# A change to a kernel

A Trainium2 kernel in raw Bass. Each change is traced through the code before it is run; then its result is given, and at the end why.

## The inputs

The reference program's inputs, by name, type and shape:

~~~text
x: float32 [2, 1024, 256]
ctx_1024: float32 [2, 64, 256]
mask_BxS2_bf1: bool [2, 64]
mask_SxS2_bk1: bool [1024, 64]
mask_BxSxS2_ik1: int32 [2, 1024, 64]
g_xattn: float32 [4]
g_ffn: float32 [4]
L0_xattn_Wq: float32 [256, 256]
L0_xattn_bq: float32 [256]
L0_xattn_Wk: float32 [256, 256]
L0_xattn_bk: float32 [256]
L0_xattn_Wv: float32 [256, 256]
L0_xattn_bv: float32 [256]
L0_xattn_Wo: float32 [256, 256]
L0_xattn_bo: float32 [256]
L0_xattn_gamma: float32 [256]
L0_xattn_beta: float32 [256]
L0_ffn_Wr: float32 [256, 8]
L0_ffn_br: float32 [8]
L0_ffn_W1: float32 [8, 256, 1024]
L0_ffn_b1: float32 [8, 1024]
L0_ffn_W2: float32 [8, 1024, 256]
L0_ffn_b2: float32 [8, 256]
L1_xattn_Wq: float32 [256, 256]
L1_xattn_bq: float32 [256]
L1_xattn_Wk: float32 [256, 256]
L1_xattn_bk: float32 [256]
L1_xattn_Wv: float32 [256, 256]
L1_xattn_bv: float32 [256]
L1_xattn_Wo: float32 [256, 256]
L1_xattn_bo: float32 [256]
L1_ffn_Wg: float32 [8, 256, 1024]
L1_ffn_Wu: float32 [8, 256, 1024]
L1_ffn_Wd: float32 [8, 1024, 256]
L2_xattn_Wq: float32 [256, 256]
L2_xattn_Wk: float32 [256, 256]
L2_xattn_Wv: float32 [256, 256]
L2_xattn_wq_h: float32 [256, 16]
L2_xattn_bq_h: float32 [16]
L2_xattn_wk_h: float32 [256, 16]
L2_xattn_bk_h: float32 [16]
L2_xattn_wv_h: float32 [256, 16]
L2_xattn_bv_h: float32 [16]
L2_xattn_Wo: float32 [256, 256]
L2_ffn_router_w: float32 [8, 256]
L2_ffn_w1: float32 [8, 256, 1024]
L2_ffn_b1: float32 [8, 1024]
L2_ffn_w2: float32 [8, 1024, 256]
L2_ffn_b2: float32 [8, 256]
L3_xattn_wq_kernel: float32 [256, 256]
L3_xattn_wq_bias: float32 [256]
L3_xattn_wk_kernel: float32 [256, 256]
L3_xattn_wk_bias: float32 [256]
L3_xattn_wv_kernel: float32 [256, 256]
L3_xattn_wv_bias: float32 [256]
L3_xattn_wo_kernel: float32 [256, 256]
L3_xattn_wo_bias: float32 [256]
L3_ffn_gate_w: float32 [256, 8]
L3_ffn_gate_b: float32 [8]
L3_ffn_w1: float32 [8, 256, 1024]
L3_ffn_b1: float32 [8, 1024]
L3_ffn_w2: float32 [8, 1024, 256]
L3_ffn_b2: float32 [8, 256]
~~~

## The kernel

This version passes the check below. Parts that the changes do not touch are left out, as marked.

~~~python
from contextlib import ExitStack
import numpy as np
import concourse.bass as bass
from concourse import mybir
ALU = mybir.AluOpType
ACT = mybir.ActivationFunctionType
AX = mybir.AxisListType
F32 = mybir.dt.float32
F32R = mybir.dt.float32r
BF16 = mybir.dt.bfloat16
U8 = mybir.dt.uint8
I32 = mybir.dt.int32
# ... lines 13 to 17 left out
NT = T // P
TB = NT // B
KD = D // P
GROUP = 4
GT = GROUP * P
NG = NT // GROUP
# ... lines 24 to 60 left out
def build(nc, a, out, subs):
    with ExitStack() as ctx:
# ... lines 63 to 91 left out
        ps = ctx.enter_context(nc.psum_tensor("ps", [P, 8, 512], F32))
# ... lines 93 to 199 left out
        tr_done, xt_done, xl_done = sem("tr_done"), sem("xt_done"), sem("xl_done")
        x_done, link_s, out_done = sem("x_done"), sem("link_s"), sem("out_done")
# ... lines 202 to 283 left out
        def _(sp):
# ... lines 285 to 335 left out
            def load_wat(n):
                if n > 0:
                    before = max(l for l in range(n) if f"attn{l}" in N)
                    sp.wait_ge(x_done, NT * (N[f"attn{before}"] + 1))
# ... lines 340 to 348 left out
            def load_vectors(layer):
                if layer == 3 and "attn1" in N:
                    sp.wait_ge(x_done, NT * (N["attn1"] + 1))
# ... lines 352 to 412 left out
            for g in range(NG):
                sp.wait_ge(x_done, NT * (len(subs) - 1) + (g + 1) * GROUP)
# ... lines 415 to 417 left out
        def _(pool):
# ... lines 419 to 425 left out
            pool.affine_select(out=ident[:, :], in_=ident[:, :], compare_op=ALU.not_equal, fill=1.0,
                               base=0, pattern=[[-1, P]], channel_multiplier=1).then_inc(const_done, 1)
            pool.affine_select(out=hmask[:, :], in_=hmask[:, :], compare_op=ALU.is_ge, fill=0.0,
                               base=0, pattern=[[-HD, HC]], channel_multiplier=1).then_inc(const_done, 1)
            pool.wait_ge(const_done, 8)
            pool.affine_select(out=hmask[:, :], in_=hmask[:, :], compare_op=ALU.is_ge, fill=0.0,
# ... lines 432 to 445 left out
            pool.affine_select(out=tri[:, :], in_=tri[:, :], compare_op=ALU.is_ge, fill=0.0,
# ... lines 447 to 604 left out
        def _(pe):
# ... lines 606 to 608 left out
            def fill(bank, count):
                for _ in range(count):
                    pe.matmul(ps[:, bank, 0:2 * P], filler[:, 0:P], filler, start=True, stop=True)
# ... lines 612 to 625 left out
            def turn_group(n, g):
                banks = TURN_BANK[n][g % 2]
                pe.wait_ge(ln_done, NT * n + GROUP * (g + 1))
                if g >= 2:
                    pe.wait_ge(xt_done, NG * n + g - 1)
                for t in range(GROUP):
                    for k in range(KD):
                        last = pe.transpose(ps[:, banks[k], t * P:(t + 1) * P],
                                            lnx[:, g * GROUP + t, k * P:(k + 1) * P], ident[:, :])
                last.then_inc(tr_done, 1)
# ... lines 636 to 651 left out
            def logits_step(layer, n, g):
# ... lines 653 to 655 left out
                if g == NG - 1:
                    fill(3 if n == 1 else 7, 6)
# ... lines 658 to 663 left out
            fill(6, 28)
            def attn0():
# ... lines 666 to 678 left out
                    blk = slice(s * GT, (s + 1) * GT)
                    for c in range(KD):
                        for k in range(KD):
                            last = mm(ps[:, c, :], wat[:, 0, k, c * P:(c + 1) * P], xT[:, k, blk], k == 0, k == KD - 1)
                    last.then_inc(a0_q, 1)
                def numerator(s):
                    b = s * B // NG
                    pe.wait_ge(a0_add, s + 1)
                    for c in range(KD):
                        for k in range(KD):
                            last = mm(ps[:, 2 + c, :], kv0[:, 1 - b, k, c * P:(c + 1) * P], q_pos[:, s % 2, k, :], k == 0, k == KD - 1)
                    last.then_inc(a0_num, 1)
                def project(s):
                    pe.wait_ge(a0_o, s + 1)
                    if s > 0:
                        pe.wait_ge(a0_res, GROUP * s)
                    for t in range(GROUP):
                        o = ps[:, 4 + t // 2, (t % 2) * D:(t % 2 + 1) * D]
                        for c in range(KD):
                            last = mm(o, q_o[:, c, t * P:(t + 1) * P], wat[:, 3, c, :], c == 0, c == KD - 1)
                    last.then_inc(a0_proj, 1)
                turn(0)
                turn(1)
                fill(7, 8)
                pe.wait_ge(in_wat, 64)
                query(0)
                pe.wait_ge(ctxT_done, 1)
                for i in (0, 1):
                    for k in range(KD):
                        last = mm(ps[:, 6, i * D:(i + 1) * D], ctxT[:, k, :], wat[:, 1 + i, k, :], k == 0, k == KD - 1)
                last.then_inc(a0_kv, 1)
                turn(2)
                turn(3)
                fill(7, 10)
                query(1)
                pe.wait_ge(a0_k, 2)
                for b in range(B):
                    r = slice(b * S2, (b + 1) * S2)
                    for k in range(KD):
                        mm(ps[:, 7 - b, k * D:(k + 1) * D], k0[r, k * P:(k + 1) * P], v0[r, :], True, True)
                pe.wait_ge(xt_done, NG)
                for b in range(B):
                    r = slice(b * S2, (b + 1) * S2)
                    for k in range(KD):
                        last = mm(ps[:, 4 + b, k:k + 1], k0[r, k * P:(k + 1) * P], ones[r, :], True, True)
                last.then_inc(a0_num, 1)
                pe.wait_ge(in_bias, bias_at[0])
                pe.wait_ge(a0_kvcopy, 2)
                for s in range(NG):
                    numerator(s)
                    if s + 2 < NG:
                        query(s + 2)
                    fill(7, A0_FILLS[s])
                    project(s)
                for g in range(NG):
                    if g >= 2:
                        fill(3, 20)
                    turn_group(1, g)
                    if g > 0:
                        logits_step(0, 1, g - 1)
                logits_step(0, 1, NG - 1)
            attn0()
            def mha(layer, m, n):
                name = f"ffn{layer - 1}"
                pe.wait_ge(in_wat, 64 * WAT[layer])
                pe.wait_ge(m_tab, 6 * (m + 1))
                for c in range(KD):
                    for k in range(KD):
                        mm(ps[:, 4, c * P:(c + 1) * P], wat[:, 1, k, c * P:(c + 1) * P], ctxT[:, k, :], k == 0, k == KD - 1)
                for b in range(B):
# ... lines 749 to 761 stand in the diff
                        pe.wait_ge(m_min, base + i)
                    for c in range(KD):
                        for k in range(KD):
                            last = mm(ps[:, 0, c * P:(c + 1) * P], wat[:, 0, k, c * P:(c + 1) * P], xT[:, k, bass.ts(i, P)], k == 0, k == KD - 1)
                    last.then_inc(m_q, 1)
                def scores(i, first=False):
                    pe.wait_ge(m_qt, 2 * (base + i + 1))
                    if not first:
                        pe.wait_ge(m_min, base + i)
                    for c in range(KD):
                        for r in range(STRIPS):
                            d = slice(r * SP_ROWS, (r + 1) * SP_ROWS)
                            last = mm(ps[:, r, D + c * P:D + (c + 1) * P], qt[d, 0, c, :],
                                      kblk[d, i // TB, c, r * SP_HEADS:(r + 1) * SP_HEADS, :], True, True)
                            if c == KD - 1:
                                last.then_inc(m_s, 1)
                def turn_probs(i, j):
                    pe.wait_ge(m_exp, base + i + 1)
                    for q in range(PAIRS):
                        last = pe.transpose(ps[:, 4 + q // 4, (q % 4) * P:(q % 4 + 1) * P], sc[:, j, 2 * q:2 * q + 2, :], ident[:, :])
                    last.then_inc(m_ptr, 1)
                def values(i):
                    pe.wait_ge(m_pt, 2 * (base + i + 1))
                    for c in range(KD):
                        for w, at in ((vblk[:, i // TB, c * (PAIRS // KD):(c + 1) * (PAIRS // KD), :], 0), (None, D)):
                            for j in range(PAIRS // KD):
                                q = j // SP_PAIRS * (KD * SP_PAIRS) + c * SP_PAIRS + j % SP_PAIRS
                                rows = slice(j * VC, (j + 1) * VC)
                                last = mm(ps[rows, 6, at + c * P:at + (c + 1) * P], hones[:, :, :] if w is None else w[:, j, :], pt[:, q, :], True, True)
                    last.then_inc(m_av, 1)
                def output(i):
                    pe.wait_ge(m_ot, base + i + 1)
                    if n > 0 or not isinstance(i, int) or i > 0:
                        pe.wait_ge(x_done, NT * n + i)
                    for c in range(KD):
                        last = mm(ps[:, 7, 0:D], ot[:, c, :], wat[:, 3, c, :], c == 0, c == KD - 1)
                    last.then_inc(m_proj, 1)
                def step(i, j, first=False, ahead=True):
                    if ahead:
                        query(i + 2)
                    else:
                        pe.wait_ge(m_min, base + NT)
                        fill(0, 6)
                    turn_probs(i, j)
                    if not ahead:
                        fill(0, 6)
                    if ahead:
                        scores(i + 2)
                    if not first:
                        output(i - 1)
# ... lines 812 to 824 stand in the diff
                step(NT - 2, 0, ahead=False)
                step(NT - 1, 1, ahead=False)
                fill(0, 6)
                output(NT - 1)
                fill(0, 26)
            def ffn1(n):
                turn_norm(n, wide=True)
                GA, GB, GC, UA, UB, UC = range(6)
                BANK = {1: (GA, UA), 6: (GA, UA), 7: (GA, UA), 4: (GA, UA), 2: (GB, UB), 5: (GC, UC), 3: (GC, UC)}
                def product(m, i, z, tp, fresh):
                    w_op, x_op = PRODUCTS[i]
                    o, w = ps[:, BANK[i][m], :], W_OPS[w_op]
                    w_hi, w_lo = pair_up[z][0][:, w, m, :], pair_up[z][1][:, w, m, :]
                    x_hi, x_lo = x_operand(0, x_op, tp), x_operand(1, x_op, tp)
                    pe.matmul(o, w_hi, x_hi, start=fresh, stop=False, skip_group_check=True)
                    pe.matmul(o, w_hi, x_lo, start=False, stop=False, skip_group_check=True)
                    pe.matmul(o, w_lo, x_hi, start=False, stop=True, skip_group_check=True).then_inc(p_early if m == 0 and i in (2, 5) else p_up, 1)
                def down(z, j, i):
                    for d in range(KD):
                        o, w = ps[:, 6 + d, :], slice(d * P, (d + 1) * P)
                        mm(o, pair_down[z][0][:, i, w], h_hi[:, 2 * i + j, :], i == 0, False)
                        mm(o, pair_down[z][0][:, i, w], h_lo[:, 2 * i + j, :], False, False)
                        last = mm(o, pair_down[z][1][:, i, w], h_hi[:, 2 * i + j, :], False, i == 1)
                    return last
                def early(z, tp, fresh_x=False):
                    for i, op in ((2, "21"), (5, "T1")):
                        if fresh_x:
                            pe.wait_ge(p_xlo, 7 * tp + X_OPS[op] + 1)
                        product(0, i, z, tp, True)
                def group(u, z, tp, first=False, fresh_x=False, fresh_next=False, end=False):
                    G = 2 * u + tp
                    before = 1 - z if tp == 0 else z
                    def need_x(op):
                        if fresh_x:
                            pe.wait_ge(p_xlo, 7 * tp + X_OPS[op] + 1)
                    if first:
                        pe.wait_ge(xt_done, NG * n + 3)
                    else:
                        pe.wait_ge(p_lo, 4 * G - 2)
                    product(1, 2, z, tp, True)
                    if first:
                        fill(UC, 24)
                    need_x("11")
                    if not first:
                        pe.wait_ge(p_act, 4 * G)
                    product(0, 1, z, tp, True)
                    need_x("22")
                    pe.wait_ge(p_copy, 6 * G + COPY["g5"])
                    product(0, 3, z, tp, False)
                    if not first:
                        pe.wait_ge(p_lo, 4 * G - 1)
                    product(1, 5, z, tp, True)
                    need_x("T2")
                    pe.wait_ge(p_sum, 6 * G + SUM["g11"])
                    product(0, 6, z, tp, False)
                    if not first:
                        pe.wait_ge(p_lo, 4 * G)
                    product(1, 1, z, tp, True)
                    if not first:
                        pe.wait_ge(p_wdown, u + tp)
                        if fresh_x:
                            pe.wait_ge(xt_done, NG * (n + 1))
                        else:
                            pe.wait_ge(p_y, 2 * (G - 1))
                        for i in range(2):
                            last = down(before, 0, i)
                        last.then_inc(p_down, 1)
                    if first:
                        pe.wait_ge(xt_done, NG * (n + 1))
                        fill(7, 40)
                    pe.wait_ge(p_copy, 6 * G + COPY["u5"])
# ... lines 896 to 952 left out
                pe.wait_ge(x_done, NT * n + GROUP)
                for i in range(3 * GROUP, NT):
                    back(i, BACK[i // 2], i % 2)
            def moe(layer, n):
# ... lines 957 to 960 left out
                fill(7, 24 if TOPK[layer] == 1 else 42)
# ... lines 962 to 971 left out
                fill(7, {0: 44, 2: 28, 3: 42}[layer])
# ... lines 973 to 981 left out
                fill(4, 44)
# ... lines 983 to 1039 left out
                fill(4, 10)
# ... lines 1041 to 1057 left out
            def attn2(n):
# ... lines 1059 to 1074 left out
                pe.wait_ge(x_done, NT * n - 2)
                fill(0, 24)
# ... lines 1077 to 1092 left out
                def scores(h):
                    pe.wait_ge(a2_qc, 2 * (h + 1))
                    pe.wait_ge(a2_kvb, 3)
                    for t in range(TB):
                        i = h * TB + t
                        last = mm(ps[:, A2_S[h], t * S2:(t + 1) * S2], qhT[:, i * P:(i + 1) * P], khT[:, h, :], True, True)
                    last.then_inc(a2_s, 1)
# ... lines 1100 to 1118 left out
                scores(0)
                query(2)
                query(3)
                fill(3, 6)
                turn_probs(0)
                scores(1)
                values(0)
                fill(0, 6)
                for i in range(NT + 1):
# ... lines 1128 to 1136 left out
                    if i > 0:
                        pe.wait_ge(a2_ot, i)
                        if i > 2:
                            pe.wait_ge(x_done, NT * n + i - 2)
# ... lines 1141 to 1143 left out
                fill(7, 40)
# ... lines 1145 to 1153 left out
        def _(act):
# ... lines 1155 to 1168 left out
            def group_rstd(j, g):
                four = slice(g * GROUP, (g + 1) * GROUP)
                act.wait_ge(var_done, GROUP * (j + 1))
                act.activation(st_std[:, four], mv[:, four, 1], ACT.Ln, bias=eps[:, :]).then_inc(std_ln, 1)
                act.wait_ge(std_ln, j + 1)
                act.activation(st_rstd[:, four], st_std[:, four], ACT.Exp, scale=-0.5).then_inc(std_done, 1)
            def norm_rstd(n, g):
                group_rstd(norm_no(n, g), g)
            def norm_tiles(k, a, b):
                for i in range(a, b):
                    act.wait_ge(nmr_done, (NG - 1) * k + i // GROUP + 1)
                    act.activation(lnx[:, i, :], xs[:, i, :], ACT.Identity, bias=nmr[:, i:i + 1], scale=st_rstd[:, i:i + 1]).then_inc(ln_done, 1)
            def copy_logits(layer, n, g):
                act.wait_ge(r_lt, NG * MOE.index(layer) + g + 1)
                act.activation(logit_rows[:, g, :], ps[:, 5 if g % 2 == 0 else 4 if n == 1 else 6, g * P:(g + 1) * P], ACT.Copy).then_inc(r_lc, 1)
            def attn0():
                def copy(g):
                    act.wait_ge(tr_done, g + 1)
                    act.activation(xT[:, :, g * GT:(g + 1) * GT], ps[:, 2 + g % 2 * 2:4 + g % 2 * 2, :], ACT.Copy).then_inc(xt_done, 1)
                def features(s):
                    act.wait_ge(a0_q, s + 1)
                    for c in range(KD):
                        act.activation(q_neg[:, s % 2, c, :], ps[:, c, :], ACT.Relu, bias=nbcol0[:, c:c + 1], scale=-1.0).then_inc(a0_r, 1)
                    for c in range(KD):
                        act.activation(q_pos[:, s % 2, c, :], ps[:, c, :], ACT.Relu, bias=bcol0[:, c:c + 1]).then_inc(a0_r, 1)
                    act.wait_ge(a0_r, 5 * s + 2)
                    act.activation(q_neg[:, s % 2, :, :], q_neg[:, s % 2, :, :], ACT.Exp, scale=-1.0).then_inc(a0_r, 1)
                def denominator(s):
                    b = s * B // NG
                    act.wait_ge(a0_add, s + 1)
                    if s > 1:
                        act.wait_ge(a0_o, s - 1)
                    for c in range(KD):
                        act.activation(q_den[:, s % 2, c, :], q_pos[:, s % 2, c, :], ACT.Identity, bias=tiny[:, :],
                                       scale=ksum0[:, b, c:c + 1]).then_inc(a0_den, 1)
                    act.wait_ge(a0_den, 4 * s + 2)
                    act.activation(q_inv[:, s % 2, :, :], q_den[:, s % 2, :, :], ACT.Ln).then_inc(a0_den, 1)
                    act.wait_ge(a0_den, 4 * s + 3)
                    act.activation(q_inv[:, s % 2, :, :], q_inv[:, s % 2, :, :], ACT.Exp, scale=-1.0).then_inc(a0_den, 1)
                act.preload_act_table_set("natural_log_exp_and_others")
                group_rstd(0, 0)
                group_rstd(1, 1)
                copy(0)
                group_rstd(2, 2)
                copy(1)
                act.wait_ge(a0_beta, 1)
                group_rstd(3, 3)
                features(0)
                act.wait_ge(a0_kmin, 1)
                act.activation(k0_min[:, :], k0_min[:, :], ACT.Exp).then_inc(a0_kexp, 1)
                copy(2)
                copy(3)
                features(1)
                act.wait_ge(a0_kvcopy, 2)
                denominator(0)
                for s in range(NG):
                    if s + 2 < NG:
                        features(s + 2)
                    if s + 1 < NG:
                        denominator(s + 1)
                    if s > 0:
                        norm_rstd(1, s - 1)
                    group_rstd(NG + 2 * s, s)
                    if s > 0:
                        norm_tiles(0, GROUP * (s - 1), GROUP * s)
                copy_group(1, 0)
                copy_group(1, 1)
            attn0()
            def mha(layer, m, n):
                act.wait_ge(m_kv, m + 1)
# ... lines 1239 to 1246 stand in the diff
                    for c in range(KD):
                        act.activation(qt[:, 0, c, :], ps[:, 0, c * P:(c + 1) * P], ACT.Identity, bias=bcol[:, c:c + 1]).then_inc(m_qt, 1)
                def exps(i, j):
                    act.wait_ge(m_sub, base + i + 1)
                    act.activation(sc[:, j, :, :], sc[:, j, :, :], ACT.Exp).then_inc(m_exp, 1)
                def probs(i):
                    act.wait_ge(m_ptr, base + i + 1)
                    for half in range(2):
                        act.activation(pt[:, half * 4:(half + 1) * 4, :], ps[:, 4 + half, :].rearrange("p (q t) -> p q t", q=4),
                                       ACT.Copy).then_inc(m_pt, 1)
                def inverse(i):
                    act.wait_ge(m_av, base + i + 1)
                    act.activation(rden[:, :, :], ps[:, 6, D:2 * D].rearrange("p (c t) -> p c t", c=KD), ACT.Ln).then_inc(m_ln, 1)
                    act.wait_ge(m_ln, base + i + 1)
                    act.activation(rden[:, :, :], rden[:, :, :], ACT.Exp, scale=-1.0).then_inc(m_rs, 1)
                def step(i, j, queries=True, more=True):
                    if queries:
                        query(i + 2)
                    probs(i)
# ... lines 1266 to 1274 stand in the diff
                exps(0, 0)
                step(0, 0)
                with act.Fori(1, NT - 4, 2) as i:
                    step(i, 1)
                    step(i + 1, 0)
                step(NT - 3, 1)
                step(NT - 2, 0, queries=False)
                step(NT - 1, 1, queries=False, more=False)
                if layer == 1:
                    for g in range(NG):
                        norm_rstd(n + 1, g)
            def ffn1(n):
                act.preload_act_table(ACT.Silu)
                def copy(g):
                    act.wait_ge(tr_done, NG * n + g + 1)
                    act.activation(xT[:, :, g * GT:(g + 1) * GT], ps[:, 2 * g:2 * g + 2, :], ACT.Copy).then_inc(xt_done, 1)
                def x_high(op, tp):
                    if op[0] == "T":
                        act.wait_ge(p_xsum, 4 * tp + int(op[1]))
                        src = x_sums[:, int(op[1]) - 1, :]
                    else:
                        act.wait_ge(xt_done, NG * n + 2 * tp + int(op[1]))
                        src = x_block(op, tp)
                    act.activation(x_operand(0, op, tp), src, ACT.Copy).then_inc(p_xhi, 1)
                def keep(G, m, i):
                    name = "gu"[m] + str(i)
                    if name in ("g2", "g5"):
                        act.wait_ge(p_early, 2 * G + COPY[name])
                    else:
                        act.wait_ge(p_up, 12 * G + UP[name])
                    if i == 3:
                        act.wait_ge(p_sum, 6 * G + SUM["gu"[m] + "11"])
                    dst = (kept5 if i == 5 else kept23)[:, m, :]
                    act.activation(dst, ps[:, 3 * m + (1 if i == 2 else 2), :], ACT.Copy).then_inc(p_copy, 1)
                def silu(G, c):
                    if c == "21":
                        act.wait_ge(p_up, 12 * G + UP["g4"])
                        src = ps[:, 0, :]
                    else:
                        act.wait_ge(p_sum, 6 * G + SUM["g" + c])
                        src = h_act[:, c == "12", :]
                    act.activation(h_act[:, c in ("12", "21"), :], src, ACT.Silu).then_inc(p_act, 1)
                def high(G, c):
                    act.wait_ge(p_h, 4 * G + CHUNK[c])
                    act.activation(h_hi[:, SLOT[c], :], ps[:, H_BANK[c], :], ACT.Copy).then_inc(p_hi, 1)
                def group(G, first=False, x_next=False, end=False):
                    if not first:
                        silu(G - 1, "21")
                        high(G - 1, "22")
                    keep(G, 1, 2)
                    if not first:
                        high(G - 1, "21")
                    keep(G, 0, 3)
                    silu(G, "11")
                    keep(G, 1, 5)
                    silu(G, "12")
                    if x_next:
                        for op in ("21", "T1", "11", "22"):
                            x_high(op, 1)
                    if not first:
                        act.wait_ge(p_down, 2 * G - 1)
                    high(G, "11")
                    keep(G, 1, 3)
                    silu(G, "22")
                    if not first:
                        act.wait_ge(p_down, 2 * G)
                    high(G, "12")
                    if x_next:
                        for op in ("T2", "T3", "T4"):
                            x_high(op, 1)
# ... lines 1345 to 1372 left out
                for g in range(NG):
                    norm_rstd(n + 1, g)
            def moe(layer, n):
# ... lines 1376 to 1381 left out
                if layer == 0:
                    weights_upper(0, 0, 0)
                    weights_upper(0, 0, 1)
                    norm_rstd(n, NG - 1)
# ... lines 1386 to 1393 left out
                else:
                    if layer == 3:
                        for g in range(NG - 1):
                            norm_rstd(n, g)
                    weights_upper(0, 0, 0)
                    norm_rstd(n, NG - 1)
# ... lines 1400 to 1450 left out
            def attn2(n):
# ... lines 1452 to 1475 left out
                for i in range(NT):
# ... lines 1477 to 1484 left out
                    if i in (7, 11, 15):
                        norm_rstd(n + 1, (i - 7) // 4)
# ... lines 1487 to 1495 left out
        def _(dve):
# ... lines 1497 to 1505 left out
            def norm_moments(n, g):
                moments(g, NT + 2 * GROUP * (g + 1) if n == 1 else NT * (n + 1) + GROUP * (g + 1))
            def norm_group(n, g):
                dve.wait_ge(std_done, norm_no(n, g) + 1)
                for i in range(g * GROUP, (g + 1) * GROUP):
                    dve.tensor_scalar(lnx[:, i, :], xs[:, i, :], mv[:, i, 0:1], st_rstd[:, i:i + 1],
                                      ALU.subtract, ALU.mult).then_inc(ln_done, 1)
            def norm(n):
                for g in range(NG):
                    norm_group(n, g)
# ... lines 1516 to 1518 left out
                dve.scalar_tensor_tensor(out=nmr[:, four], in0=mv[:, four, 0], scalar=-1.0, in1=st_rstd[:, four],
                                         op0=ALU.mult, op1=ALU.mult).then_inc(nmr_done, 1)
            def next_stats(n, i):
                if n + 1 < len(subs):
                    dve.wait_ge(x_done, NT * n + i + 1)
                    dve.bn_stats(bn[:, i, :], xs[:, i, :]).then_inc(bn_done, 1)
            def attn0():
                def first_norm(g):
                    dve.wait_ge(std_done, g + 1)
                    for i in range(g * GROUP, (g + 1) * GROUP):
                        dve.tensor_scalar(lnx[:, i, :], xs[:, i, :], mv[:, i, 0:1], st_rstd[:, i:i + 1],
                                          ALU.subtract, ALU.mult).then_inc(ln_done, 1)
                def features(s):
                    dve.wait_ge(a0_r, 5 * (s + 1))
                    dve.tensor_tensor(q_pos[:, s % 2, :, :], q_pos[:, s % 2, :, :], q_neg[:, s % 2, :, :], ALU.add).then_inc(a0_add, 1)
                def quotient(s):
                    dve.wait_ge(a0_den, 4 * (s + 1))
                    dve.wait_ge(a0_num, s + 2)
                    dve.tensor_tensor(q_o[:, :, :], ps[:, 2:4, :], q_inv[:, s % 2, :, :], ALU.mult).then_inc(a0_o, 1)
                def residual(s):
                    dve.wait_ge(a0_proj, s + 1)
                    for t in range(GROUP):
                        i = s * GROUP + t
                        dve.wait_ge(a0_bo, i + 1)
                        dve.tensor_tensor(lnx[:, i, :], lnx[:, i, :], ps[:, 4 + t // 2, (t % 2) * D:(t % 2 + 1) * D], ALU.add).then_inc(a0_res, 1)
                    for i in range(s * GROUP, (s + 1) * GROUP):
                        dve.wait_ge(a0_res, i + 1)
                        dve.bn_stats(bn[:, i, :], lnx[:, i, :]).then_inc(bn_done, 1)
                    moments(s, NT + 2 * GROUP * s + GROUP)
                def second_norm(s):
                    dve.wait_ge(a0_beta, 2)
                    dve.wait_ge(std_done, NG + 2 * s + 1)
                    for i in range(s * GROUP, (s + 1) * GROUP):
                        dve.scalar_tensor_tensor(out=lnx[:, i, :], in0=lnx[:, i, :], scalar=mv[:, i, 0:1], in1=brow0[:, 3, :],
                                                 op0=ALU.subtract, op1=ALU.mult).then_inc(a0_gam, 1)
                    dve.wait_ge(a0_xb, GROUP * (s + 1))
                    for i in range(s * GROUP, (s + 1) * GROUP):
                        dve.wait_ge(a0_gam, i + 1)
                        dve.scalar_tensor_tensor(out=xs[:, i, :], in0=lnx[:, i, :], scalar=st_rstd[:, i:i + 1], in1=xs[:, i, :],
                                                 op0=ALU.mult, op1=ALU.add).then_inc(x_done, 1)
                    for i in range(s * GROUP, (s + 1) * GROUP):
                        next_stats(0, i)
                for g in range(NG):
                    dve.wait_ge(in_x[g], 16)
                    for i in range(g * GROUP, (g + 1) * GROUP):
                        dve.bn_stats(bn[:, i, :], xs[:, i, :]).then_inc(bn_done, 1)
                    moments(g, GROUP * (g + 1))
                    if g > 0:
                        first_norm(g - 1)
                first_norm(NG - 1)
                dve.wait_ge(a0_kv, 1)
                dve.wait_ge(in_bias, bias_at[0])
                link(dve.tensor_tensor(k0[:, :], ps[:, 6, 0:D], brow0[:, 0, :], ALU.add))
                dve.tensor_scalar(k0_min[:, :], k0[:, :], 0.0, None, ALU.min).then_inc(a0_kmin, 1)
                dve.tensor_tensor(v0[:, :], ps[:, 6, D:2 * D], brow0[:, 1, :], ALU.add).then_inc(a0_k, 1)
                dve.wait_ge(a0_kexp, 1)
                dve.scalar_tensor_tensor(out=k0[:, :], in0=k0[:, :], scalar=0.0, in1=k0_min[:, :], op0=ALU.max, op1=ALU.add).then_inc(a0_k, 1)
                features(0)
                dve.wait_ge(a0_num, 1)
                dve.tensor_copy(ksum0[:, :, :], ps[:, 4:6, 0:KD]).then_inc(a0_kvcopy, 1)
                dve.tensor_copy(kv0[:, :, :, :], ps[:, 6:8, :].rearrange("p b (k e) -> p b k e", k=KD)).then_inc(a0_kvcopy, 1)
                for s in range(NG):
                    quotient(s)
                    if s > 0:
                        second_norm(s - 1)
                        norm_moments(1, s - 1)
                    residual(s)
                    if s > 0:
                        shift(1, s - 1)
                second_norm(NG - 1)
                norm_moments(1, NG - 1)
# ... lines 1590 to 1596 stand in the diff
                                                   op0=ALU.mult, op1=ALU.add)
                    if TOPK[layer] == 2:
                        link(ins)
                        ins = dve.scalar_tensor_tensor(out=xs[:, i, :], in0=y_second[:, i, :], scalar=r_w[:, 1, i:i + 1], in1=xs[:, i, :],
                                                       op0=ALU.mult, op1=ALU.add)
# ... lines 1602 to 1607 stand in the diff
                    for c in range(KD):
                        dve.tensor_tensor(kblk[:, b, c, :, :], kt[:, c, b * S2:(b + 1) * S2].unsqueeze(1).to_broadcast([P, HC, S2]),
                                          hmask[:, :].unsqueeze(2).to_broadcast([P, HC, S2]), ALU.mult).then_inc(m_kblk, 1)
                dve.wait_ge(m_kv, m + 1)
                dve.wait_ge(m_tab, 6 * m + 1)
                dve.wait_ge(in_bias, bias_at[layer])
                for b in range(B):
                    for r in range(2):
                        h = slice(r * S2, (r + 1) * S2)
                        dve.tensor_tensor(vblk[h, b, :, r * HD:(r + 1) * HD],
                                          ps[h, 5, b * D:(b + 1) * D].rearrange("p (q r d) -> p q r d", r=2, d=HD)[:, :, r, :],
                                          brow[h, 0, :].rearrange("p (q r d) -> p q r d", r=2, d=HD)[:, :, r, :],
                                          ALU.add).then_inc(m_kblk, 1)
                base = NT * m
                def bounds_of_mask():
                    dve.wait_ge(in_mask, 16 * MASKS[layer])
                    if layer == 1:
                        nb = B
                        src = mask8[:, 0:B, :]
                    else:
                        nb = NT
                        src = mask32[:, :, :]
                    link(dve.tensor_scalar(bmask[:, 0:nb, :], src, 0.0, BIG, ALU.not_equal, ALU.mult))
                    link(dve.tensor_scalar(bmask[:, 0:nb, :], bmask[:, 0:nb, :], MASKED[layer], None, ALU.add))
                def bound(i, j):
                    dve.wait_ge(m_s, STRIPS * (base + i + 1))
                    row_ = i // TB if layer == 1 else i
                    dve.tensor_tensor(sc[:, j, :, :].rearrange("p (r h) s -> p r h s", r=STRIPS),
                                      ps[:, 0:STRIPS, D:2 * D].rearrange("p r (h s) -> p r h s", s=S2),
                                      bmask[:, bass.ds(row_, 1), :].unsqueeze(1).to_broadcast([P, STRIPS, KD * SP_HEADS, S2]), ALU.min).then_inc(m_min, 1)
                def maxima(i, j):
                    dve.wait_ge(m_min, base + i + 1)
                    dve.tensor_reduce(smax[:, j, :], sc[:, j, :, :], AX.X, ALU.max).then_inc(m_max, 1)
                def heads(i):
                    dve.wait_ge(m_rs, base + i + 1)
                    dve.tensor_tensor(ot[:, :, :], ps[:, 6, 0:D].rearrange("p (c t) -> p c t", c=KD), rden[:, :, :], ALU.mult).then_inc(m_ot, 1)
                def residual(i):
                    dve.wait_ge(m_proj, base + i + 1)
                    dve.wait_ge(m_bo, (NT + 1) * m + i + 2)
                    dve.scalar_tensor_tensor(out=xs[:, i, :], in0=ps[:, 7, 0:D], scalar=gates[:, layer:layer + 1], in1=xs[:, i, :],
                                             op0=ALU.mult, op1=ALU.add).then_inc(x_done, 1)
                def step(i, j, first=False, ahead=True):
                    if ahead:
                        bound(i + 2, j)
                        maxima(i + 2, j)
                    if not first:
                        residual(i - 1)
                    heads(i)
# ... lines 1656 to 1668 stand in the diff
                step(0, 0, first=True)
                with dve.Fori(1, NT - 4, 2) as i:
                    step(i, 1)
                    step(i + 1, 0)
                step(NT - 3, 1)
                step(NT - 2, 0, ahead=False)
                step(NT - 1, 1, ahead=False)
                for g in range(NG - 1):
                    norm_moments(n + 1, g)
                residual(NT - 1)
                next_stats(n, NT - 1)
                norm_moments(n + 1, NG - 1)
            def ffn1(n):
                norm(n)
                def x_sum(i, tp):
                    lhs, rhs = {1: (x_block("12", tp), x_block("11", tp)), 2: (x_block("22", tp), x_sums[:, 0, :]),
                                3: (x_block("22", tp), x_block("12", tp)), 4: (x_block("21", tp), x_sums[:, 1, :])}[i]
                    if i in (2, 4):
                        dve.wait_ge(p_xsum, 4 * tp + i - 1)
                    dve.tensor_tensor(x_sums[:, i - 1, :], lhs, rhs, ALU.subtract).then_inc(p_xsum, 1)
                def x_low(op, tp):
                    dve.wait_ge(p_xhi, 7 * tp + X_OPS[op] + 1)
                    src = x_sums[:, int(op[1]) - 1, :] if op[0] == "T" else x_block(op, tp)
                    dve.tensor_tensor(x_operand(1, op, tp), src, x_operand(0, op, tp).bitcast(F32), ALU.subtract).then_inc(p_xlo, 1)
                def add(G, c, m):
                    last = {"11": "1", "12": "6", "22": "7"}[c]
                    dve.wait_ge(p_up, 12 * G + UP["gu"[m] + last])
                    dve.wait_ge(p_copy, 6 * G + COPY["gu"[m] + {"11": "2", "12": "3", "22": "5"}[c]])
                    kept = (kept5 if c == "22" else kept23)[:, m, :]
                    dst = ps[:, H_BANK[c], :] if m == 1 else h_act[:, c == "12", :]
                    dve.tensor_tensor(dst, ps[:, 3 * m, :], kept, ALU.add).then_inc(p_sum, 1)
                def product(G, c):
                    dve.wait_ge(p_act, 4 * G + CHUNK[c])
                    if c == "21":
                        dve.wait_ge(p_up, 12 * G + UP["u4"])
                    else:
                        dve.wait_ge(p_sum, 6 * G + SUM["u" + c])
                    bank = ps[:, H_BANK[c], :]
                    dve.tensor_tensor(bank, h_act[:, c in ("12", "21"), :], bank, ALU.mult).then_inc(p_h, 1)
                def lower(G, c):
                    dve.wait_ge(p_hi, 4 * G + CHUNK[c])
                    dve.tensor_tensor(h_lo[:, SLOT[c], :], ps[:, H_BANK[c], :], h_hi[:, SLOT[c], :].bitcast(F32),
                                      ALU.subtract).then_inc(p_lo, 1)
                def add_up(G, tp, j, fresh=False):
                    dve.wait_ge(p_down, 2 * G + j + 1)
                    blk = slice((2 * tp + j) * GT, (2 * tp + j + 1) * GT)
                    if fresh:
                        dve.tensor_copy(xT[:, :, blk], ps[:, 6:8, :]).then_inc(p_y, 1)
                    else:
                        dve.tensor_tensor(xT[:, :, blk], xT[:, :, blk], ps[:, 6:8, :], ALU.add).then_inc(p_y, 1)
                def group(G, tp, first=False, fresh=False, x_next=False, x_now=False):
                    if not first:
                        product(G - 1, "21")
                        lower(G - 1, "22")
                    if x_now:
                        x_low("T2", 1)
                    add(G, "11", 0)
                    if not first:
                        lower(G - 1, "21")
                    add(G, "12", 0)
                    add(G, "11", 1)
                    product(G, "11")
                    if x_now:
                        x_low("T3", 1)
                        x_low("T4", 1)
                    if x_next:
                        dve.wait_ge(xt_done, NG * (n + 1))
                        for i in range(4):
                            x_sum(i + 1, 1)
                        x_low("21", 1)
# ... lines 1739 to 1778 left out
                for i in range(NT):
# ... lines 1780 to 1782 left out
                    dve.scalar_tensor_tensor(out=xs[:, i, :], in0=ps[:, BACK[i // 2], i % 2 * D:(i % 2 + 1) * D], scalar=gates[:, 5:6], in1=xs[:, i, :],
                                             op0=ALU.mult, op1=ALU.add).then_inc(x_done, 1)
                    if i > 0:
                        next_stats(n, i - 1)
                    if i in (4, 8, 12):
                        norm_moments(n + 1, i // 4 - 1)
                next_stats(n, NT - 1)
                norm_moments(n + 1, NG - 1)
# ... lines 1791 to 1794 left out
            def choose(mark, scores, top):
                link(dve.scalar_tensor_tensor(out=r_key[:, :, :], in0=scores, scalar=top, in1=per_expert(desc[:, :]), op0=ALU.is_equal, op1=ALU.mult))
# ... lines 1797 to 1893 left out
            def moe(layer, n):
                name = f"ffn{layer}"
                nth, cap, items, tiles = MOE.index(layer), CAP[layer], ITEMS[layer], IR[layer] // P
                if layer:
                    norm(n)
# ... lines 1899 to 1953 left out
                if layer == 3:
                    for g in range(NG):
                        add_rows(layer, n, g)
# ... lines 1957 to 1962 left out
            def attn2(n):
# ... lines 1964 to 1984 left out
                norm_group(n, 0)
                norm_group(n, 1)
# ... lines 1987 to 1992 left out
                norm_group(n, 2)
                norm_group(n, 3)
# ... lines 1995 to 2002 left out
                for i in range(NT):
# ... lines 2004 to 2006 left out
                    dve.scalar_tensor_tensor(out=xs[:, i, :], in0=ps[:, A2_PROJ[i % 2], 0:D], scalar=gates[:, 2:3], in1=xs[:, i, :],
                                             op0=ALU.mult, op1=ALU.add).then_inc(x_done, 1)
                    if i > 0:
                        next_stats(n, i - 1)
                    if i in (4, 8, 12):
                        norm_moments(n + 1, i // 4 - 1)
                next_stats(n, NT - 1)
                norm_moments(n + 1, NG - 1)
# ... lines 2015 to 2036 left out
    for layer, names in ((1, "L1_xattn_b{}"), (3, "L3_xattn_w{}_bias")):
# ... lines 2038 to 2041 left out
    for layer in (0, 1):
# ... lines 2043 to 2046 left out
    for layer, (router, w, b) in {0: ("L0_ffn_Wr", "W", "b"), 2: ("L2_ffn_router_w", "w", "b"), 3: ("L3_ffn_gate_w", "w", "b")}.items():
# ... lines 2048 to 2060 left out
~~~

## The check

Each version is built for the chip and then run in the instruction-level simulator with its race detector on. The run must end, and the outputs must be finite and agree with the reference within bounds. A version can fail by a data race, a semaphore race, a deadlock, NaN or inf, wrong values, a read of memory that it has not written, or a refusal by the build. The simulator fills memory that was never written with NaN and refuses most reads of bytes that still belong to an earlier tile.

## Change 1, to the kernel above

~~~diff
--- before.py
+++ after.py
@@ -749,13 +749,12 @@
                     for k in range(KD):
                         last = mm(ps[:, 5, b * D:(b + 1) * D], ctxD[:, k, b, :, :], wat[:, 2, k, :], k == 0, k == KD - 1)
                 last.then_inc(m_kv, 1)
-                pe.wait_ge(x_done, NT * n - 4)
-                fill(0, 30)
+                pe.wait_ge(x_done, NT * (n - 1) + GROUP + 2)
+                fill(0, 14)
                 pe.wait_ge(y_copied, EXPERTS[name] + ITEMS[layer - 1])
                 turn_group(n, 0)
                 pe.wait_ge(m_kblk, 8 * (m + 1))
                 pe.wait_ge(m_tab, 6 * (m + 1))
-                turn_group(n, 1)
                 base = NT * m
                 def query(i, first=False):
                     if not first:
@@ -812,13 +811,16 @@
                     values(i)
                 pe.wait_ge(xt_done, NG * n + 1)
                 query(0, True)
+                scores(0, True)
+                fill(7, 8)
+                turn_group(n, 1)
+                fill(7, 6)
                 turn_group(n, 2)
-                scores(0, True)
                 turn_group(n, 3)
                 query(1)
                 scores(1)
                 pe.wait_ge(xt_done, NG * (n + 1))
-                fill(7, 32)
+                fill(7, 10)
                 step(0, 0, first=True)
                 for i in range(1, NT - 2):
                     step(i, i % 2)
@@ -1239,8 +1241,6 @@
                 act.wait_ge(in_bias, bias_at[layer])
                 for c in range(KD):
                     act.activation(kt[:, c, :], ps[:, 4, c * P:(c + 1) * P], ACT.Identity, bias=bcol[:, KD + c:KD + c + 1]).then_inc(m_kt, 1)
-                for g in range(NG):
-                    norm_rstd(n, g)
                 base = NT * m
                 def query(i):
                     act.wait_ge(m_q, base + i + 1)
@@ -1266,9 +1266,13 @@
                     if more:
                         exps(i + 1, 1 - j)
                     inverse(i)
+                norm_rstd(n, 0)
+                norm_rstd(n, 1)
                 copy_group(n, 0)
                 query(0)
+                norm_rstd(n, 2)
                 copy_group(n, 1)
+                norm_rstd(n, 3)
                 copy_group(n, 2)
                 copy_group(n, 3)
                 query(1)
@@ -1590,7 +1594,7 @@
                 dve.wait_ge(ln_done, NT + 3 * GROUP)
                 norm_group(1, NG - 1)
             attn0()
-            def add_rows(layer, n, g):
+            def add_rows(layer, n, g, split=False):
                 dve.wait_ge(fetched[g], 16 * FETCHED[layer])
                 for i in range(g * GROUP, (g + 1) * GROUP):
                     ins = dve.scalar_tensor_tensor(out=xs[:, i, :], in0=lnx[:, i, :], scalar=r_w[:, 0, i:i + 1], in1=xs[:, i, :],
@@ -1602,6 +1606,8 @@
                     ins.then_inc(x_done, 1)
                     if i > 0:
                         next_stats(n, i - 1)
+                    if split and g > 0 and i % GROUP == 0:
+                        norm_moments(n + 1, g - 1)
             def mha(layer, m, n):
                 dve.wait_ge(m_kt, KD * (m + 1))
                 for b in range(B):
@@ -1656,13 +1662,13 @@
                     if not first:
                         next_stats(n, i - 1)
                 for g in range(NG):
-                    add_rows(layer - 1, n - 1, g)
+                    add_rows(layer - 1, n - 1, g, split=True)
                     if g > 0:
-                        norm_moments(n, g - 1)
+                        norm_group(n, g - 1)
                 next_stats(n - 1, NT - 1)
                 norm_moments(n, NG - 1)
-                norm(n)
                 bounds_of_mask()
+                norm_group(n, NG - 1)
                 for j in range(2):
                     bound(j, j)
                     maxima(j, j)
~~~

### Trace

**Step 1. The diff, hunk by hunk.**
- PE `mha` head: the `x_done` wait drops from `NT*n - 4` to `NT*(n-1) + GROUP + 2`. The bank 0 fill shrinks from 30 to 14, and `turn_group(n, 1)` leaves this place.
- PE `mha` start: `scores(0, True)` moves ahead of turns 1, 2 and 3. `fill(7, 8)` and `fill(7, 6)` are new, and the last fill is 10.
- ACT `mha`: the loop of four `norm_rstd(n, g)` goes.
- ACT start: the four calls return, interleaved with `copy_group` and `query(0)` (`std_ln`, `std_done`, `st_rstd`).
- DVE `add_rows`: a `split` argument, with `norm_moments(n + 1, g - 1)` at a group's first tile.
- DVE `mha`: `norm_group(n, g - 1)` enters the loop, `bounds_of_mask()` comes before `norm_group(n, NG - 1)`, and `norm(n)` goes.

**Step 2. Sizes.** `m_kblk` reaches 8 per attention: KD\*B from `kblk` plus 2\*B from `vblk`. The two column halves, `c*P`, give D = 256 with KD = 2 and P = 128, so B = 2. Pairs fill `ps[:, 4 + q // 4]` in two halves of 4, hence 8 pairs and 16 heads. Two heads make 128 rows, so S2 = 64. One score chunk of P columns is `SP_HEADS * S2`, so SP_HEADS = 2 and STRIPS = 16/(2\*2) = 4. Scores therefore occupy banks 0 to 3, columns 256 to 511. The BACK loop and `if i in (7, 11, 15)` fit NT = 16, NG = 4.

**Step 3. DVE statistics counts.** Does the earlier `norm_moments` wait for a count that is not issued yet? `add_rows(layer - 1, n - 1, g, split=True)` calls `norm_moments(n, g - 1)`. Its threshold is `NT*(n+1) + GROUP*g`.
- g=0: no call.
- g=1, i=4: `next_stats(n-1, 3)` stands just before and brings `bn_done` to NT\*(n+1)+4, which equals the threshold.
- g=2, i=8: 8 and 8.
- g=3, i=12: 12 and 12.
- After the loop, `next_stats(n - 1, NT - 1)` gives 16 for group 3.

Each group is called once, in order. The layer 3 tail call has no `split`, so it is unchanged.

**Step 4. norm_group inside the loop.** `norm_group(n, g-1)` overwrites `lnx` tiles of group g-1, and `add_rows` reads fetched rows from `lnx`. At g=1 tiles 0..3 are written, while `add_rows(0)` read them. The write waits on `std_done`. ACT gives that after `var_done`, which follows the `bn_done` wait, and each `bn_stats` waited for `x_done`, incremented by the last instruction that adds the tile. The read is thus complete.

Fetches still in flight target groups 2 and 3, since `fetched[g]` gates tiles of group g only. That the fetch itself is cut the same way rests on left-out SP lines; `add_rows` already relies on it. The scalars `mv` and `st_rstd` are ready through the same chain, so the Trainium skill's warning on the Vector engine about stale same-engine `[P,1]` reads is met.

**Step 5. A cycle among ACT, PE and DVE?** `norm_rstd(n, 2)` now stands behind ACT `query(0)`.
- DVE: add 0; add 1 with moments 0; norm 0 needs rstd 0. ACT issues that as soon as `kt` is done.
- DVE: add 2 with moments 1; norm 1 needs rstd 1, next on ACT.
- PE: `x_done >= NT*(n-1)+6` is met in add 1. Turn 0 needs `ln_done` NT\*n+4, from norm 0. `m_kblk` was produced before any `add_rows`; `m_tab` at the same value was already waited for at the head of PE `mha`.
- ACT `copy_group(n, 0)` gets turn 0 and gives `xt_done` NG\*n+1. PE `query(0, True)` follows, then ACT `query(0)`. None of this needs group 2.
- ACT rstd 2 needs moments 2, in DVE add 3, which stands after norm 1. Norm 1 needs only rstd 1, issued before the copy.
- DVE norm 2 gets rstd 2. Moments 3 follow without needing PE.
- PE turn 1 needs norm 1; ACT copy 1 then runs; rstd 3 needs moments 3.
- DVE `bounds_of_mask` waits for `in_mask`, then norm 3 gets rstd 3.
- PE turn 2 needs `xt_done` NG\*n+1 and norm 2; turn 3 needs NG\*n+2 and norm 3.
- PE `query(1)` waits for `m_min` base+1, from DVE `bound(0,0)` after norm 3, whose scores were issued long before.

Every wait points to something already issued; no cycle appears. The SP mask load stands in left-out lines, so whether it waits for the last `ln_done` cannot be read.

**Step 6. Banks of the turns.** Could turn 1 or 2 destroy the scores of tile 0, now issued before them? `TURN_BANK` is left out, but the old order constrains it. Old `scores(0)` came after turn 2 without waiting for its copy (`m_qt` comes before `copy_group(n, 1)` on ACT), so set 0 is outside banks 0..3. Old turn 3 came after `scores(0)`, with `bound(0,0)` behind norm 3 but not behind that turn's transposes; set 1 has to be outside banks 0..3 too. Turn 0 runs ahead of the `m_kblk` wait while bank 5 may still be read by `vblk`, so set 0 is not 5. Neither should it hold 4, whose `kt` read by ACT precedes `m_kblk`. Set 0 is {6, 7} and set 1 is {4, 5}. The moved scores keep banks 0..3 to themselves.

**Step 7. The new fills on bank 7.** `fill(7, 8)` overwrites columns 0..255 of bank 7, where turn 0's output lay. PE waited for `xt_done, NG * n + 1` before `query(0, True)`, so ACT has finished that copy. `fill(7, 6)` follows turn 1, which went to 4 and 5, and precedes turn 2, whose transposes overwrite bank 7 with whole tiles. TensorE matmuls complete in program order by the Trainium skill's TensorE page, so no fill lands on top of turn 2. `fill(7, 10)` stands behind `xt_done, NG * (n + 1)`. ACT and DVE touch neither 6 nor 7 during the first two fills.

**Step 8. Turn 1 in banks 4 and 5.** It still follows `m_kblk, 8 * (m + 1)`, which covers the reads of `kt` and of bank 5. Turn 3 waits for `xt_done` NG\*n+2, which is copy 1. Step 0 writes probabilities to 4 and 5 only after all copies.

**Step 9. The lowered wait before fill(0, 14).** Bank 0 may have carried an expert product, and the `y_copied` wait stands after the fill. Does `x_done` at tile 6 still cover it? Tile 5 of `add_rows` needs `fetched[1]`, a fetch of rows that may come from any expert, so all expert rows had to be stored and hence copied out. The old wait leaned on the same argument with `fetched[2]`. The fetch's own waits are left out; a fetch per group that started before all stores would give wrong rows in any version. This is the least visible spot.

**Step 10. scores(0) itself.** It waits for `m_qt, 2*(base+1)`, so ACT has finished reading bank 0 before new columns of it are written, and `qt` is complete. `kblk` is covered by `m_kblk`. `qt` is next overwritten by ACT `query(1)`, after PE `query(1)`, which follows scores 0 in PE order. DVE reads banks 0..3 only after `m_s`.

**Step 11. xT and bounds.** `copy_group(n, 0)` now writes `xT` earlier, but behind `ln_done` of group 0, thus behind `add_rows(1)` and the experts. `bmask` is rewritten after the previous attention's bounds on the same engine, long complete; its two writes are joined by `link`. `bound(0,0)` reads it after the second `link`. No new operand kind or memory is introduced.

**Step 12. Forecast.** No fault follows from the printed lines. The riskiest new access is `fill(7, 6)` after turn 1, with the moved scores beside it; the bank split forced by the old order and `pe.wait_ge(xt_done, NG * n + 1)` close it. What doubt remains lies in the earlier bank 0 fill and the mask load, whose other sides are not printed. A pass is expected.

Verdict before the run: it passes the check (chance of passing: 86 in 100).

### Result

The version passed the check.

## Why change 1 passed

A near version failed with a data race:

~~~text
PsumBankConflict: PSUM bank conflict (core 0): Activation READ(ps) and the earlier PE WRITE(ps) both use PSUM bank 7, partitions 0-31, and nothing orders them: the earlier instruction is PE instruction #2114 and engine Activation is only synchronized with PE instructions through #2108.
Prior Instruction I-2680 :  PE Matmult out=[dt.float32@ps_set+3584:[[4096, 128], [1, 256]]] in=[dt.bfloat16@ident_set:[[256, 128], [1, 256]], dt.bfloat16@ident_set:[[256, 128], [1, 128]]] start_tensor_calc=True stop_tensor_calc=True tile_size=(128, 128) tile_position=(0, 0) 
[cut]
~~~

From that version to this one:

~~~diff
--- before.py
+++ after.py
@@ -815,7 +815,6 @@
                 fill(7, 8)
                 turn_group(n, 1)
-                fill(7, 8)
+                fill(7, 6)
                 turn_group(n, 2)
-                fill(7, 6)
                 turn_group(n, 3)
                 query(1)
~~~

The change places dummy matmuls among the transposes. `fill` writes columns 0 to 255 of bank 7, and turns 0 and 2 put data there that Activation later copies out.

Both early fills are safe by position. `fill(7, 8)` stands after `pe.wait_ge(xt_done, NG * n + 1)`, so copy 0 has read the bank. `fill(7, 6)` stands after turn 1, in the other bank set, and before turn 2. TensorE matmuls complete in program order, and copy 2 waits for the increment at turn 2's last transpose, which covers that fill. `fill(7, 10)` follows `pe.wait_ge(xt_done, NG * (n + 1))`.

The near version had a `fill(7, 6)` between turns 2 and 3. Copy 2's semaphore covers PE only up to turn 2's last transpose. The message gives synchronisation through #2108 and the conflict at #2114, six instructions later, which fits that fill of six. Its `Matmult` writes 256 columns at offset 3584, which is 7 × 512. The message does not name the reading copy; copy 2 is the likely one. Without that line nothing writes bank 7 between turn 2 and its copy.

The rule, one bank and quadrant not touched by two engines without order, is in the Trainium skill's PSUM page and in the message. Such a fill could also overwrite transposed data.

The trace in hindsight. The forecast was right. Step 7 decided it: it places `fill(7, 6)` before turn 2 and behind copy 0, and step 12 names it the riskiest access. Step 6 gives a false reason for keeping banks 4 and 5 out of set 0: turn 0 waits for `ln_done` of group 0, and DVE issues that norm after the `vblk` reads of bank 5 and after the `m_kt` wait that covers the reads of bank 4, as step 5 already says of `m_kblk`. The old order therefore does not force the split {6, 7} and {4, 5}, as step 12 claims. `TURN_BANK` is not printed; the near message supports only bank 7 being a bank that Activation reads there. Step 9 rested on the left-out fetch waits, step 5 on the left-out mask load, and step 4 on the left-out SP fetch. The pass shows no failure from these in the simulator, and settles nothing about the chip.

To carry over. When filler matmuls are put between transposes, check that each one writing a bank stands behind a wait on the completion of that bank's previous reader and before the first transpose that writes the bank again.
